# A change to a kernel

A Trainium2 kernel in raw Bass for eight cores. Each change is traced through the code before it is run; then its result is given, and at the end why.

## The inputs

From the reference program:

~~~python
kernel_name = 'mk_rec_standalone_d1_rec_r8_22a765'
~~~

The reference program's inputs, by name, type and shape, before any split over the cores:

~~~text
r_numeric_feats: float32 [1024, 13]
r_user_input: int32 [1024]
r_item_input: int32 [1024]
r_categorical_feats: int32 [1024, 26]
L0_rec_user_emb: float32 [12500, 64]
L0_rec_item_emb: float32 [12500, 64]
L0_rec_cat_tables: float32 [26, 1250, 64]
L0_rec_num_W: float32 [13, 64]
L0_rec_num_b: float32 [13, 64]
L0_rec_Wc: float32 [4, 2624, 2624]
L0_rec_bc: float32 [4, 2624]
L0_rec_W0: float32 [2624, 1024]
L0_rec_b0: float32 [1024]
L0_rec_Wh: float32 [3, 1024, 1024]
L0_rec_bh: float32 [3, 1024]
L0_rec_Wf: float32 [3648, 1]
L0_rec_bf: float32 [1]
~~~

## The kernel

This version passes the check below. Parts that the changes do not touch are left out, as marked.

~~~python
import concourse.bass as bass
from concourse import mybir
from contextlib import ExitStack
P = 128
CORES = 8
BATCH = 1024
EMB, N_NUM, N_CAT, VOCAB, N_ROWS = 64, 13, 26, 1250, 12500
D = (2 + N_NUM + N_CAT) * EMB
MLP = 1024
NF = N_CAT + 2
FULL = D // P
HALF = D - FULL * P
HT = MLP // P
NUM0, CAT0 = 2 * EMB, (2 + N_NUM) * EMB
NUM_TILES = (CAT0 - NUM0 + P - 1) // P
L3_COLS = D + 2
SLOT = 2640
RAW, HEADS = 7, 4
BANK = 512
BLOCK = 32
FW_ROWS = P - 2
DENSE_BANK, TURN_BANK = 6, 7
CROSS = [438, 438, 436, 438, 438, 436]
CROSS_L3 = [438, 438, 438, 512, 512, 288]
N_CROSS = 6
XB = 438
LOOKED_UP = [0] + list(range(CAT0, D, P))
X0_GROUPS = [(0, 4), (4, 8), (8, 12), (12, 14)]
X_GROUPS = [(4 * q, 4 * q + 4) for q in range(5)] + [(20, 21)]
H_GROUPS = [(0, 4), (4, 8)]
N_GATHERS = [8, 8, 8, 4]
class Phase:
    def __init__(self, name, weight, source, chunks, bank0, tiles, col0=0, half=None, spans=(), cuts=None, loads=None):
        self.name, self.weight, self.source, self.chunks, self.bank0 = name, weight, source, chunks, bank0
        self.cols, self.col0, self.tiles, self.half = sum(chunks), col0, tiles, half
        self.at = [sum(chunks[:c]) for c in range(len(chunks) + 1)]
        self.n_tiles, self.n_chunks = len(tiles), len(chunks)
        self.spans = [(0, len(chunks))] * (len(tiles) - len(spans)) + list(spans)
        self.first_closing = len(tiles) - max(1, len(spans))
        self.cuts, self.loads = cuts or {}, loads or {}
    def closes(self, t):
        return t >= self.first_closing
    def width(self, t):
        if t == self.half:
            return self.at[self.n_chunks // 2]
        c0, c1 = self.spans[t]
        return self.at[c1] - self.at[c0]
    def pieces(self, t):
        n, w = len(self.tiles[t]), self.width(t)
        if n > 1 and t in self.cuts:
            return [(j * w, (j + 1) * w) for j in range(n)]
        if t in self.cuts:
            ends = [self.at[c] for c in self.cuts[t]]
            return list(zip([0] + ends[:-1], ends))
        return [(0, n * w)]
    def transfers(self, t):
        return self.pieces(t) if t in self.loads else [(0, len(self.tiles[t]) * self.width(t))]
def singles(rows, first=0):
    return [[(row, first + k)] for k, row in enumerate(rows)]
NUM_ROWS = list(range(NUM0, CAT0, P))
ALL_ROWS, H_ROWS = list(range(0, D, P)), list(range(0, MLP, P))
NUM_ORDER = singles(NUM_ROWS[:5]) + [[(NUM_ROWS[6], 6)], [(NUM_ROWS[5], 5)]]
X_ORDER = singles(ALL_ROWS[:19]) + [[(ALL_ROWS[20], 20)], [(ALL_ROWS[19], 19)]]
UP = singles(LOOKED_UP)
UP_FIVES = [[s for (s,) in UP[a:b]] for a, b in ((0, 5), (5, 10), (10, 14))]
H_FOURS = [[s for (s,) in singles(H_ROWS)[a:b]] for a, b in H_GROUPS]
NUM_PAIRS = [[(NUM_ROWS[k], k), (NUM_ROWS[k + 1], k + 1)] for k in (0, 2, 4)]
L3_LAST = [s for (s,) in UP[-3:]]
L3_SPANS = [(0, 2), (2, 3), (3, 4), (4, 5), (5, 6)]
TWOS = [2, 4, 6]
PHASES = [
    Phase("NM", ("w0", 0), "num", [BANK, BANK], DENSE_BANK, NUM_PAIRS[:2] + [[(NUM_ROWS[6], 6)], NUM_PAIRS[2]], half=2),
# ... lines 73 to 79 left out
    Phase("L2", ("wc", 2), "x2", CROSS, 0, X_ORDER, half=19, cuts={20: TWOS}),
    Phase("H1a", ("wh", 1), "h1", [BANK], DENSE_BANK, H_FOURS),
    Phase("H1b", ("wh", 1), "h1", [BANK], DENSE_BANK, H_FOURS, col0=BANK),
    Phase("N3", ("w3t", 0), "num", CROSS_L3, 0, NUM_ORDER, half=5, cuts={6: TWOS}),
    Phase("H2a", ("wh", 2), "h2", [BANK], DENSE_BANK, H_FOURS),
    Phase("H2b", ("wh", 2), "h2", [BANK], TURN_BANK, H_FOURS, col0=BANK),
    Phase("L3", ("w3t", 0), "y", CROSS_L3, 0, UP[:-3] + [L3_LAST] * 5, spans=L3_SPANS,
          cuts={**{t: TWOS for t in range(4, 11)}, **{t: 0 for t in range(11, 16)}}, loads={11, 12, 13, 14, 15})]
PH = {ph.name: ph for ph in PHASES}
INSIDE = {("L1", 7): "Mb", ("L2", 7): "H0b", ("N3", 2): "H1b"}
ORDER = ["N0", "NM", "L0", "Ma", "L1", "H0a", "L2", "H1a", "N3", "H2a", "H2b", "L3"]
TILES = []
for _name in ORDER:
    for _t in range(PH[_name].n_tiles):
# ... lines 94 to 96 left out
PIECES_BEFORE, PE_BEFORE, AT_STREAM = [0], [0], [0]
# ... lines 98 to 101 left out
IN_LOADS = [i for i, (_ph, _t) in enumerate(TILES) if len(_ph.transfers(_t)) > 1]
BIAS_ROW0, _row = {}, 0
for _name, _n in (("M", 8), ("L0", 21), ("L3", 21), ("L1", 21), ("L2", 21), ("H", 24), ("wf", 8)):
    BIAS_ROW0[_name] = _row
    _row += _n
N_BIAS_ROWS = _row
L1_AT, L2_AT, H_AT = 0, 32, 64
N_HB = 8
HB = {"H0a": 0, "H0b": 1, "H1a": 2, "H1b": 3, "H2a": 4, "H2b": 5, "wf": 6}
TURNS = {("N0", 6): [("x0", 0)], ("L0", 2): [("x0", 1)], ("L0", 5): [("x0", 2)], ("L0", 8): [("x0", 3)],
         ("Ma", 2): [("x1", 0)], ("L1", 1): [("x1", 1)], ("L1", 3): [("x1", 2)], ("L1", 5): [("x1", 3)],
         ("Mb", 0): [("x1", 4)], ("L1", 8): [("x1", 5)], ("L1", 10): [("h0", 0)], ("L1", 12): [("h0", 1)],
         ("L2", 0): [("x2", 0)], ("L2", 2): [("x2", 1)], ("L2", 4): [("x2", 2)], ("L2", 6): [("x2", 3)],
         ("H0b", 0): [("x2", 4)], ("L2", 8): [("x2", 5)], ("L2", 11): [("h1", 0)], ("L2", 13): [("h1", 1)],
         ("N3", 3): [("h2", 0)], ("N3", 5): [("h2", 1)]}
PLACES = [(ph.name, t) for ph, t in TILES]
def later(at, n):
    return PLACES[PLACES.index(at) + n]
SPLIT_AFTER = {("N0", 6): 1, ("Ma", 2): 1, ("L1", 1): 1, ("L2", 0): 0, ("L2", 2): 1}
SPLITS = {later(at, SPLIT_AFTER.get(at, 2)): groups for at, groups in TURNS.items()}
SPLITS.update({("L1", 15): [("y", 0)], ("L1", 17): [("y", 1)], ("L1", 19): [("y", 2)], ("L2", 9): [("y", 3)]})
IN_TURN = [g for ph, t in TILES for g in TURNS.get((ph.name, t), [])]
X_OUT = {("Ma", 2): "L0", ("L2", 0): "L1", ("N3", 0): "L2"}
X_DONE = {"L0": 0, "L1": N_CROSS, "L2": 2 * N_CROSS}
RELU_OUT = {("L1", 1): "Ma", ("L1", 8): "Mb", ("L2", 1): "H0a", ("L2", 8): "H0b", ("H1b", 0): "H1a", ("N3", 3): "H1b"}
RELU_NO = {"Ma": 1, "Mb": 2, "H0a": 3, "H0b": 4, "H1a": 5, "H1b": 6}
BANK_AFTER = {"Mb": 1, "H1b": 5, "H2a": 6}
LOGIT_OUT = {("L3", 0): [6], ("L3", 3): [7], ("L3", 14): [0, 1], ("L3", 15): [2]}
LOGIT_AT_END = [3, 4, 5]
FW_HEADS = {("NM", 1): [("N0", 0, 6)], ("L0", 1): [("NM", 0, 2)], ("H2a", 1): [("N3", 0, 3)], ("H2b", 0): [("N3", 3, 6)]}
FW_RESTS = {("NM", 2): [("N0", 0, 6)], ("L0", 1): [("NM", 0, 2)], ("H2a", 1): [("N3", 0, 3)], ("H2b", 0): [("N3", 3, 6)]}
FW_NO = {"N0": 0, "NM": 6, "N3": 8}
NUM_PE, NUM_OUT = ("N0", 1), ("N0", 3)
BIAS_HEADS, BIAS_RESTS, V_SPLIT = ("N0", 0), ("N0", 0), ("N0", 2)
SCALE_F = ("L2", 16)
SPREAD_PE = {("L2", 12): 0, ("L2", 15): 1}
SPREAD_OUT = {("L2", 14): 0, ("L2", 17): 1}
ONES_X = ("N3", 1)
SP_BIAS_OUT, SP_FW_BIAS, SP_ROWS, SP_L3_BIAS = 12, 18, 20, 86
SMALL_AT, _col = {}, 0
for _name, _n in (("idx", NF), ("idx_c", 3 * NF), ("f", NUM_TILES * BLOCK), ("bias", P), ("ident", P), ("v", P),
                  ("marks", N_HB), ("wfc", len(LOOKED_UP)), ("f_wf", NUM_TILES)):
    SMALL_AT[_name] = (_col, _col + _n)
    _col += _n
SMALL_COLS = _col
def groups_of(kind):
    return X0_GROUPS if kind in ("x0", "y") else H_GROUPS if kind[0] == "h" else X_GROUPS
def group_holding(kind, pos):
    return [q for q, (a, b) in enumerate(groups_of(kind)) if a <= pos < b][0]
def chunk_reaching(pos):
    return [c for c in range(N_CROSS) if sum(CROSS[:c + 1]) >= min((pos + 1) * P, D)][0] + 1
def pe_after(i):
    return PE_BEFORE[i + 1]
def chunk_done(name, c):
    for i, (ph, t) in enumerate(TILES):
        if ph.name == name and ph.closes(t) and ph.spans[t][0] <= c < ph.spans[t][1]:
            return PE_BEFORE[i] + c - ph.spans[t][0] + 1
def build(nc, stream, table, small_in, fold, out):
    f32, f32r, i32 = mybir.dt.float32, mybir.dt.float32r, mybir.dt.int32
    ALU, ACT = mybir.AluOpType, mybir.ActivationFunctionType
    bias_dram = nc.dram_tensor("bias_parts", (2, N_BIAS_ROWS * P), f32, kind="Internal").ap()
    n_up = len(LOOKED_UP)
    with ExitStack() as ctx:
        def sb(name, shape, dt=f32):
            return ctx.enter_context(nc.sbuf_tensor(name, shape, dt))
        def sem(name):
            return ctx.enter_context(nc.semaphore(name))
        raw = sb("raw", [P, RAW, SLOT])
        w_lo = nc.alloc_sbuf_tensor_at("w_lo", [P, RAW, SLOT], f32r, offset=nc.sbuf_base - RAW * SLOT * 4)
        w_hi = sb("w_hi", [P, HEADS, SLOT], f32r)
        x0, x = sb("x0", [P, D]), sb("x", [P, D + HALF])
        h = sb("h", [P, MLP])
        st_hi = {"x0": sb("x0T_hi", [P, n_up, P], f32r), "x": sb("xT_hi", [P, FULL + 1, P], f32r),
                 "h": sb("hT_hi", [P, HT, P], f32r)}
        st_lo = {"x0": sb("x0T_lo", [P, n_up, P], f32r), "x": sb("xT_lo", [P, FULL + 1, P], f32r),
                 "h": sb("hT_lo", [P, HT, P], f32r)}
        small = sb("small", [P, SMALL_COLS])
        def part_of(name):
            return small[:, SMALL_AT[name][0]:SMALL_AT[name][1]]
        f_raw = part_of("f").rearrange("p (t c) -> p t c", c=BLOCK)
        f_blocks = sb("f_blocks", [P, NUM_TILES, 4, BLOCK], f32r)
        f_wf, v_raw, v = part_of("f_wf"), part_of("v"), sb("v", [P, P], f32r)
        fw_dense = st_hi["h"][:].rearrange("p t c -> p (t c)")
        fw_cross = st_hi["x"][:].rearrange("p t c -> p (t c)")
        wfh = sb("wfh", [P, MLP])
        y_tmp = wfh[:, 0:BANK]
        wfc, ident = part_of("wfc"), part_of("ident")
        num_fold, feat = h[0:N_NUM + 1, 0:N_NUM * EMB], h[0:N_NUM + 1, N_NUM * EMB:N_NUM * EMB + P]
        bias, bias_hi, bias_lo = part_of("bias"), sb("bias_hi", [P, P], f32r), sb("bias_lo", [P, P], f32r)
        rows = sb("rows", [P, BANK], f32r)
        marks, sel = part_of("marks"), sb("sel", [P, N_HB, P], f32r)
        idx, idx_ok = part_of("idx").bitcast(i32), sb("idx_ok", [P, NF], i32)
        idx_c, idx_f = part_of("idx_c").rearrange("p (k n) -> p k n", k=3), sb("idx_f", [P, 3, NF])
        part, res = sb("part", [P, 8]), sb("res", [1, P])
        one, warm = sb("one", [1, 1]), sb("warm", [1, 1])
        ps = ctx.enter_context(nc.psum_tensor("ps", [P, 8, BANK], f32))
        s_small, s_fold, s_idx_ok = sem("s_small"), sem("s_fold"), sem("s_idx_ok")
# ... lines 199 to 201 left out
        s_fw_bias, s_l3_bias, s_rows = sem("s_fw_bias"), sem("s_l3_bias"), sem("s_rows")
        s_sel, s_one = sem("s_sel"), sem("s_one")
        s_spread, s_wfh = sem("s_spread"), sem("s_wfh")
# ... lines 205 to 209 left out
        s_hi, s_lo, s_pe = sem("s_hi"), sem("s_lo"), sem("s_pe")
        kinds = ("x0", "x1", "h0", "x2", "h1", "h2")
        s_turned = {k: sem(f"s_turned_{k}") for k in kinds}
        s_head = {k: sem(f"s_head_{k}") for k in kinds + ("y",)}
        s_rest = {k: sem(f"s_rest_{k}") for k in kinds + ("y",)}
        s_fw_hi, s_fw = sem("s_fw_hi"), sem("s_fw")
        s_x, s_relu = sem("s_x"), sem("s_relu")
        s_y_sum, s_y = sem("s_y_sum"), sem("s_y")
        s_part, s_logit, s_res, s_stored = sem("s_part"), sem("s_logit"), sem("s_res"), sem("s_stored")
        s_chain = sem("s_chain")
        block = ctx.enter_context(nc.Block())
        def slot(buf, i, a, b, where=slice(0, P)):
            return buf[where, i % buf.shape[1], a:b]
        def loaded(i, piece):
            if i in IN_LOADS:
                return s_load[(i, piece)], 16
            return s_raw[i % RAW], 16 * len([j for j in range(i % RAW, i + 1, RAW) if j not in IN_LOADS])
        def stationary(kind):
            return "x0" if kind in ("x0", "y") else kind[0]
        @block.sync
        def _(sp):
            sp.dma_start(small[:], small_in).then_inc(s_small, 16)
            for i, (ph, t) in enumerate(TILES):
                if i == SP_BIAS_OUT:
                    sp.wait_ge(s_bias_split, 2)
                    for part_no, b in enumerate((bias_hi, bias_lo)):
                        sp.dma_start(bias_dram[part_no].rearrange("(p c) -> p c", c=P),
                                     b[0:N_BIAS_ROWS].bitcast(f32)).then_inc(s_bias_out, 16)
                if i == SP_FW_BIAS:
                    sp.wait_ge(s_bias_out, 32)
                    for name, fw, n in (("M", fw_dense, MLP), ("L0", fw_cross, D)):
                        r0 = BIAS_ROW0[name] * P
                        sp.dma_start(fw[FW_ROWS:P, 0:n].bitcast(f32), bias_dram[:, r0:r0 + n]).then_inc(s_fw_bias, 16)
                if i == SP_ROWS:
                    for name, p0, n, w in (("L1", L1_AT, N_CROSS, XB), ("L2", L2_AT, N_CROSS, XB), ("H", H_AT, N_HB, BANK)):
                        r0 = BIAS_ROW0[name] * P
                        for part_no in range(2):
                            sp.dma_start(rows[p0 + part_no * n:p0 + (part_no + 1) * n, 0:w].bitcast(f32),
                                         bias_dram[part_no, r0:r0 + n * w].rearrange("(c k) -> c k", k=w)
                                         ).then_inc(s_rows, 16)
                if i >= RAW:
                    sp.wait_ge(s_pe, pe_after(i - RAW))
                if i == SP_L3_BIAS:
                    r0 = BIAS_ROW0["L3"] * P
                    sp.dma_start(fw_cross[FW_ROWS:P, 0:L3_COLS].bitcast(f32), bias_dram[:, r0:r0 + L3_COLS]
                                 ).then_inc(s_l3_bias, 16)
                for n, (a, b) in enumerate(ph.transfers(t)):
                    src = stream[AT_STREAM[i] + P * a:AT_STREAM[i] + P * b].rearrange("(p c) -> p c", p=P)
                    sp.dma_start(slot(raw, i, a, b), src).then_inc(loaded(i, n)[0], 16)
            sp.wait_ge(s_res, 1)
            sp.dma_start(out.rearrange("p c -> c p"), res[:]).then_inc(s_stored, 16)
            sp.wait_ge(s_stored, 16)
        @block.gpsimd
        def _(pool):
            pool.wait_ge(s_idx_ok, 1)
            def gather(q, j, at):
                nc.gpsimd.indirect_dma_start(
                    out=x0[:, at:at + EMB], out_offset=None, in_=table,
                    in_offset=bass.IndirectOffsetOnAxis(ap=idx_ok[:, j:j + 1], axis=0)).then_inc(s_gather[q], 16)
            gather(0, N_CAT, 0)
            gather(0, N_CAT + 1, EMB)
            for j in range(N_CAT):
                gather((j + 2) // 8, j, CAT0 + j * EMB)
            pool.wait_ge(s_relu, RELU_NO["Mb"])
            for q, (a, b) in enumerate(X0_GROUPS):
                if q > 0:
                    pool.wait_ge(s_rest["y"], q)
                heads, rests = (s["x0"][:, a:b, :].rearrange("p t c -> p (t c)") for s in (st_hi, st_lo))
                nc.gpsimd.tensor_tensor(y_tmp[:, 0:(b - a) * P], heads, rests, ALU.add).then_inc(s_y_sum, 1)
        def fw_chunk(name, c):
            ph = PH[name]
            return ps[:, ph.bank0 + c, 0:ph.chunks[c]], (fw_dense if name == "NM" else fw_cross)[:, ph.at[c]:ph.at[c + 1]]
        @block.scalar
        def _(act):
            def f_heads():
                for b in (0, 2, 3):
                    ins = nc.scalar.copy(f_blocks[:, :, b, :], f_raw)
                ins.then_inc(s_f_hi, 1)
            def split_heads(kind, q):
                a, b = groups_of(kind)[q]
                if kind == "y":
                    z = y_tmp[:, 0:(b - a) * P]
                    act.wait_ge(s_y_sum, q + 1)
                    for j in range(b - a):
                        tile = z[:, j * P:(j + 1) * P]
                        ins = nc.scalar.activation(tile, tile, ACT.Copy, scale=wfc[:, a + j:a + j + 1])
                    ins.then_inc(s_y, 1)
                    act.wait_ge(s_y, q + 1)
                else:
                    z = ps[:, TURN_BANK, 0:(b - a) * P]
                    act.wait_ge(s_turned[kind], q + 1)
                nc.scalar.copy(st_hi[stationary(kind)][:, a:b, :].rearrange("p t c -> p (t c)"), z).then_inc(s_head[kind], 1)
            act.dma_start(h[0:N_NUM + 1, 0:N_NUM * EMB + P], fold).then_inc(s_fold, 16)
            act.wait_ge(s_one, 1)
            nc.scalar.activation(warm[:], one[:], ACT.Sigmoid)
            act.wait_ge(s_small, 16)
            f_heads()
            for i, (ph, t) in enumerate(TILES):
                at = (ph.name, t)
                if at == BIAS_HEADS:
                    nc.scalar.copy(bias_hi[0:N_BIAS_ROWS], bias[0:N_BIAS_ROWS]).then_inc(s_bias_split, 1)
                if at == V_SPLIT:
                    nc.scalar.copy(v[:], v_raw).then_inc(s_v_hi, 1)
                if at == NUM_OUT:
                    act.wait_ge(s_num_mm, 2)
                    nc.scalar.copy(x0[:, NUM0:NUM0 + 416], ps[:, DENSE_BANK, 0:416]).then_inc(s_num, 1)
                for name, c0, c1 in FW_HEADS.get(at, []):
                    for c in range(c0, c1):
                        z, kept = fw_chunk(name, c)
                        act.wait_ge(s_pe, chunk_done(name, c))
                        nc.scalar.copy(kept[0:FW_ROWS], z[0:FW_ROWS]).then_inc(s_fw_hi, 1)
                if at in RELU_OUT:
                    name = RELU_OUT[at]
                    col0 = PH[name].col0
                    act.wait_ge(s_pe, chunk_done(name, 0))
                    nc.scalar.activation(h[:, col0:col0 + BANK], ps[:, DENSE_BANK, :], ACT.Relu).then_inc(s_relu, 1)
                for kind, q in SPLITS.get(at, []):
                    split_heads(kind, q)
                if at == SCALE_F:
                    act.wait_ge(s_f_scaled, 1)
                    f_heads()
                if at in SPREAD_OUT:
                    c = SPREAD_OUT[at]
                    act.wait_ge(s_rest["y"], len(X0_GROUPS))
                    act.wait_ge(s_spread, c + 1)
                    nc.scalar.copy(wfh[:, c * BANK:(c + 1) * BANK], ps[:, DENSE_BANK, :]).then_inc(s_wfh, 1)
                if i >= HEADS:
                    act.wait_ge(s_pe, pe_after(i - HEADS))
                n_loaded = 0
                for n, (a, b) in enumerate(ph.pieces(t)):
                    if n == 0 or i in IN_LOADS:
                        act.wait_ge(*loaded(i, n))
                    nc.scalar.copy(slot(w_hi, i, a, b), slot(raw, i, a, b)).then_inc(s_hi, 1)
            act.wait_ge(s_logit, 1)
            nc.scalar.activation(res[:], ps[0:1, DENSE_BANK, 0:P], ACT.Sigmoid).then_inc(s_res, 1)
        @block.vector
        def _(dve):
            n_chain = [0]
            def link(ins):
                n_chain[0] += 1
                ins.then_inc(s_chain, 1)
                dve.wait_ge(s_chain, n_chain[0])
            def f_rests(times):
                dve.wait_ge(s_f_hi, times)
                nc.vector.tensor_tensor(f_blocks[:, :, 1, :], f_raw, f_blocks[:, :, 0, :], ALU.subtract
                                        ).then_inc(s_f, 1)
            def split_rests(kind, q):
                a, b = groups_of(kind)[q]
                z = ps[:, TURN_BANK, 0:(b - a) * P] if kind != "y" else y_tmp[:, 0:(b - a) * P]
                heads, rests = (s[stationary(kind)][:, a:b, :].rearrange("p t c -> p (t c)") for s in (st_hi, st_lo))
                dve.wait_ge(s_head[kind], q + 1)
                nc.vector.tensor_tensor(rests, z, heads, ALU.subtract).then_inc(s_rest[kind], 1)
            def x_read_out(layer, c):
                a, b = PH[layer].at[c], PH[layer].at[c + 1]
                z = ps[:, c, 0:b - a]
                dve.wait_ge(s_pe, chunk_done(layer, c))
                if layer == "L0":
                    dve.wait_ge(s_num, 2)
                if c == N_CROSS - 1 and layer != "L2":
                    nc.vector.scalar_tensor_tensor(x[:, D:D + HALF], z[:, b - a - HALF:], 1.0, x0[:, D - HALF:D],
                                                   ALU.add, ALU.mult)
                nc.vector.scalar_tensor_tensor(x[:, a:b], z, 1.0, x0[:, a:b], ALU.add, ALU.mult).then_inc(s_x, 1)
            def dense_logit(name):
                ph = PH[name]
                w = wfh[:, ph.col0:ph.col0 + BANK]
                k = N_CROSS + ph.col0 // BANK
                dve.wait_ge(s_wfh, 2)
                dve.wait_ge(s_pe, chunk_done(name, 0))
                nc.vector.scalar_tensor_tensor(w, ps[:, ph.bank0, :], 0.0, w, ALU.max, ALU.mult,
                                               accum_out=part[:, k:k + 1]).then_inc(s_part, 1)
            def cross_logit(c):
                ph = PH["L3"]
                a, b = ph.at[c], ph.at[c + 1]
                if c == 0:
                    dve.wait_ge(s_x, 3 * N_CROSS)
                dve.wait_ge(s_pe, chunk_done("L3", c))
                nc.vector.scalar_tensor_tensor(x[:, a:b], ps[:, c, 0:b - a], 1.0, x[:, a:b],
                                               ALU.mult, ALU.mult, accum_out=part[:, c:c + 1]).then_inc(s_part, 1)
            nc.vector.memset(one[:], 1.0).then_inc(s_one, 1)
            dve.wait_ge(s_small, 16)
            size, top, base = (idx_c[:, k] for k in range(3))
            n, wrap, at_row = (idx_f[:, k] for k in range(3))
# ... lines 392 to 394 left out
            link(nc.vector.scalar_tensor_tensor(n, at_row, 0.0, top, ALU.max, ALU.min))
            nc.vector.tensor_tensor(idx_ok[:], n, base, ALU.add).then_inc(s_idx_ok, 1)
            f_rests(1)
            for i, (ph, t) in enumerate(TILES):
                at = (ph.name, t)
                if at == BIAS_RESTS:
                    dve.wait_ge(s_bias_split, 1)
                    nc.vector.tensor_tensor(bias_lo[0:N_BIAS_ROWS], bias[0:N_BIAS_ROWS], bias_hi[0:N_BIAS_ROWS],
                                            ALU.subtract).then_inc(s_bias_split, 1)
                    nc.vector.tensor_copy(sel[:], marks.unsqueeze(2).to_broadcast([P, N_HB, P])).then_inc(s_sel, 1)
                if at == V_SPLIT:
                    dve.wait_ge(s_v_hi, 1)
                    v_rest = v[3 * BLOCK:FW_ROWS]
                    nc.vector.tensor_tensor(v_rest, v_raw[3 * BLOCK:FW_ROWS], v_rest, ALU.subtract).then_inc(s_v, 1)
                if at == NUM_OUT:
                    dve.wait_ge(s_num_mm, 2)
                    nc.vector.tensor_copy(x0[:, NUM0 + 416:CAT0], ps[:, TURN_BANK, 0:416]).then_inc(s_num, 1)
                for name, c0, c1 in FW_RESTS.get(at, []):
                    for c in range(c0, c1):
                        z, kept = fw_chunk(name, c)
                        block2 = slice(2 * BLOCK, 3 * BLOCK)
                        dve.wait_ge(s_fw_hi, FW_NO[name] + c + 1)
                        nc.vector.tensor_tensor(kept[block2], z[block2], kept[block2], ALU.subtract).then_inc(s_fw, 1)
                if at in X_OUT:
                    for c in range(N_CROSS):
# ... lines 420 to 422 left out
                if at == SCALE_F:
                    nc.vector.tensor_tensor(f_raw, f_raw, f_wf.unsqueeze(2).to_broadcast(
                        [P, NUM_TILES, BLOCK]), ALU.mult).then_inc(s_f_scaled, 1)
                    f_rests(2)
                if at == ONES_X:
                    nc.vector.memset(x[:, D:L3_COLS], 1.0)
                for c in LOGIT_OUT.get(at, []):
                    if c >= N_CROSS:
                        dense_logit("H2a" if c == N_CROSS else "H2b")
                    else:
                        cross_logit(c)
                for n, (a, b) in enumerate(ph.pieces(t)):
                    dve.wait_ge(s_hi, PIECES_BEFORE[i] + n + 1)
                    nc.vector.tensor_tensor(slot(w_lo, i, a, b), slot(raw, i, a, b), slot(w_hi, i, a, b),
                                            ALU.subtract).then_inc(s_lo, 1)
            for c in LOGIT_AT_END:
                cross_logit(c)
        @block.tensor
        def _(pe):
            def transposes(kind, q):
                a, b = groups_of(kind)[q]
                before = IN_TURN.index((kind, q)) - 1
                if before < 0:
                    pe.wait_ge(s_num, 2)
                    pe.wait_ge(s_small, 16)
                elif (kind, q) == ("x0", 1):
                    pe.wait_ge(s_fw, FW_NO["NM"] + 2)
                else:
                    pe.wait_ge(s_rest[IN_TURN[before][0]], IN_TURN[before][1] + 1)
                if kind == "x0":
                    pe.wait_ge(s_gather[q], 16 * N_GATHERS[q])
                elif kind[0] == "x":
                    pe.wait_ge(s_x, X_DONE["L0" if kind == "x1" else "L1"] + chunk_reaching(b - 1))
                else:
                    pe.wait_ge(s_relu, 2 * int(kind[1]) + q + 1)
                src = {"x0": x0, "x1": x, "x2": x}.get(kind, h)
                for j, pos in enumerate(range(a, b)):
                    col = LOOKED_UP[pos] if kind == "x0" else pos * P
                    mm = nc.tensor.transpose(ps[:, TURN_BANK, j * P:(j + 1) * P], src[:, col:col + P], ident)
                mm.then_inc(s_turned[kind], 1)
            def bias_rows(ph, c, p0, n, mark, start):
                k = slice(p0, p0 + 2 * n)
                w = ph.chunks[c]
                return nc.tensor.matmul(ps[:, ph.bank0 + c, 0:w], sel[k, mark, :], rows[k, 0:w], start=start, stop=False,
                                        skip_group_check=not start)
            for i, (ph, t) in enumerate(TILES):
                at = (ph.name, t)
                if at == NUM_PE:
                    pe.wait_ge(s_fold, 16)
                    for c in range(2):
                        nc.tensor.matmul(ps[:, DENSE_BANK + c, 0:416], feat, num_fold[:, c * 416:(c + 1) * 416],
                                         start=True, stop=True).then_inc(s_num_mm, 1)
                for kind, q in TURNS.get(at, []):
                    transposes(kind, q)
                if at in SPREAD_PE:
                    c = SPREAD_PE[at]
                    pe.wait_ge(s_relu, RELU_NO["H0b"])
                    if c > 0:
                        pe.wait_ge(s_wfh, c)
                    k = slice(H_AT, H_AT + 2 * N_HB)
                    nc.tensor.matmul(ps[:, DENSE_BANK, :], sel[k, HB["wf"] + c, :], rows[k], start=True, stop=True
# ... lines 484 to 494 left out
                def product(c, st, pos, moving, off, start=False, stop=False):
                    a, n = off + ph.at[c], ph.chunks[c]
                    where = slice(0, P)
                    if half:
                        where = slice(0, HALF) if c < middle else slice(HALF, P)
                        a -= ph.at[middle] if c >= middle else 0
                    return nc.tensor.matmul(ps[:, ph.bank0 + c, 0:n], st[where, pos, :], moving[where, a:a + n],
                                            start=start, stop=stop, skip_group_check=ph.name in ("L1", "L2"))
                def piece_with(c, off):
                    a = off + ph.at[c]
                    if half and c >= middle:
                        a -= ph.at[middle]
                    return PIECES_BEFORE[i] + 1 + [n for n, (_, b) in enumerate(ph.pieces(t)) if a < b][0]
# ... lines 508 to 515 left out
                if opens and ph.source[0] == "h":
# ... lines 517 to 524 left out
                    elif ph.name == "H2b":
                        pe.wait_ge(s_rest["h2"], len(H_GROUPS))
                    else:
                        pe.wait_ge(s_relu, BANK_AFTER[ph.name])
                    bias_rows(ph, 0, H_AT, N_HB, HB[ph.name], True)
                    first = False
                if opens and ph.name == "NM":
                    pe.wait_ge(s_num, 2)
                    pe.wait_ge(s_rest["x0"], 1)
                if opens and ph.name in ("Ma", "Mb"):
                    pe.wait_ge(s_v, 1)
                    pe.wait_ge(s_fw_bias, 32)
                    if ph.name == "Ma":
                        pe.wait_ge(s_fw, FW_NO["NM"] + 2)
                    if ph.name == "Mb":
                        pe.wait_ge(s_relu, BANK_AFTER["Mb"])
                    nc.tensor.matmul(ps[:, DENSE_BANK, :], v[:], fw_dense[:, ph.col0:ph.col0 + BANK], start=True, stop=False)
                    first = False
                if at == ("L0", ph.n_tiles - 1) or (opens and ph.name == "L3"):
                    pe.wait_ge(s_v, 1)
                    if ph.name == "L0":
                        pe.wait_ge(s_fw_bias, 32)
                    else:
                        pe.wait_ge(s_l3_bias, 16)
                    for c in range(N_CROSS):
                        if ph.name == "L3":
                            pe.wait_ge(s_fw, FW_NO["N3"] + c + 1)
                        nc.tensor.matmul(ps[:, c, 0:ph.chunks[c]], v[:], fw_cross[:, ph.at[c]:ph.at[c + 1]],
                                         start=ph.name == "L3", stop=False)
                    first = False
                if num:
                    pe.wait_ge(s_f, 2 if ph.name == "N3" else 1)
                else:
                    pe.wait_ge(s_rest[ph.source], max(group_holding(ph.source, pos) for pos, _ in slabs) + 1)
                if ph.closes(t):
                    steps = [(c, j) for c in chunks for j in range(len(slabs))]
                    if ph.spans[t] != (0, ph.n_chunks):
                        steps = [(c, j) for j in range(len(slabs)) for c in chunks]
                    for c, j in steps:
# ... lines 564 to 568 left out
                        mm = product(c, hi, pos, rests, off, stop=(j == len(slabs) - 1))
                        if j == len(slabs) - 1:
                            mm.then_inc(s_pe, 1)
                    continue
                for j, (pos, off) in enumerate(slabs):
                    for c in chunks:
                        pe.wait_ge(s_hi, piece_with(c, off))
                        if first and j == 0 and ph.name == "L0":
                            pe.wait_ge(s_fw, FW_NO["N0"] + c + 1)
                        if first and j == 0 and ph.name == "N3":
                            pe.wait_ge(s_x, X_DONE["L2"] + c + 1)
                        product(c, hi, pos, heads, off, start=(first and j == 0))
                    if lo is not None:
                        for c in chunks:
                            product(c, lo, pos, heads, off)
                for pos, off in slabs:
                    for c in chunks:
                        pe.wait_ge(s_lo, piece_with(c, off))
                        mm = product(c, hi, pos, rests, off)
                mm.then_inc(s_pe, 1)
            for k in list(range(N_CROSS, 8)) + list(range(N_CROSS)):
                pe.wait_ge(s_part, k - N_CROSS + 1 if k >= N_CROSS else k + 3)
                mm = nc.tensor.matmul(ps[0:1, DENSE_BANK, 0:P], part[:, k:k + 1], ident, start=(k == N_CROSS),
                                      stop=(k == N_CROSS - 1))
            mm.then_inc(s_logit, 1)
def kernel(**inputs):
    import numpy as np
# ... lines 596 to 599 left out
    f4 = np.float32
    wf = v["Wf"][:, 0]
    w3t = np.zeros((1, D, L3_COLS), f4)
# ... lines 603 to 606 left out
    for ph, t in TILES:
# ... lines 608 to 620 left out
    bias = np.zeros((N_BIAS_ROWS, P), f4)
    def place(name, b, shift=0):
        at = BIAS_ROW0[name] * P + shift
        bias.reshape(-1)[at:at + b.size] = b
# ... lines 625 to 627 left out
    at = PH["L1"].at
# ... lines 629 to 633 left out
    marks = np.zeros((P, N_HB), f4)
# ... lines 635 to 642 left out
    v_in = np.zeros((4, BLOCK, BATCH), f4)
    v_in[:, :N_NUM + 1] = feats
    v_in = v_in.reshape(P, BATCH)
    v_in[FW_ROWS:] = 1
    n_rows = N_NUM * EMB
    f_in, f_scale = np.zeros((NUM_TILES * P, BLOCK), f4), np.ones(NUM_TILES * P, f4)
    for j in range(N_NUM):
        f_in[j * EMB:(j + 1) * EMB, j] = v["num_W"][j]
# ... lines 651 to 655 left out
    idx = np.concatenate([v["categorical_feats"], v["user_input"][:, None], v["item_input"][:, None]], axis=1)
# ... lines 657 to 666 left out
    for core in range(CORES):
        mine = slice(core * P, (core + 1) * P)
        small = np.zeros((P, SMALL_COLS), f4)
        own = {"idx": np.ascontiguousarray(idx[mine].astype(np.int32)).view(f4), "v": v_in[:, mine]}
        for name, a in {**fixed, **own}.items():
            small[:, SMALL_AT[name][0]:SMALL_AT[name][1]] = a
        maps.append({"stream": stream, "table": np.ascontiguousarray(table), "small_in": small,
                     "fold": np.concatenate([fold, feats[:, mine]], axis=1)})
    nc = bacc.Bacc("TRN2", target_bir_lowering=False, num_devices=CORES)
    aps = [nc.dram_tensor(k, a.shape, mybir.dt.from_np(a.dtype), kind="ExternalInput").ap()
           for k, a in maps[0].items()]
    o = nc.dram_tensor("prob", (P, 1), mybir.dt.float32, kind="ExternalOutput").ap()
# ... lines 679 to 682 left out
~~~

## The check

Each version is built for the chip and then run in the instruction-level simulator with its race detector on. The run must end, and the outputs must be finite and agree with the reference within bounds. A version can fail by a data race, a semaphore race, a deadlock, NaN or inf, wrong values, a read of memory that it has not written, or a refusal by the build. The simulator fills memory that was never written with NaN and refuses most reads of bytes that still belong to an earlier tile.

## Change 1, to the kernel above

~~~diff
--- before.py
+++ after.py
@@ -65,8 +65,9 @@
 UP_FIVES = [[s for (s,) in UP[a:b]] for a, b in ((0, 5), (5, 10), (10, 14))]
 H_FOURS = [[s for (s,) in singles(H_ROWS)[a:b]] for a, b in H_GROUPS]
 NUM_PAIRS = [[(NUM_ROWS[k], k), (NUM_ROWS[k + 1], k + 1)] for k in (0, 2, 4)]
-L3_LAST = [s for (s,) in UP[-3:]]
-L3_SPANS = [(0, 2), (2, 3), (3, 4), (4, 5), (5, 6)]
+N3_LAST = [(NUM_ROWS[k], k) for k in (3, 4, 5)]
+N3_SPANS = [(0, 2), (2, 3), (3, 4), (4, 5), (5, 6)]
+N3_TILES = [[(NUM_ROWS[k], k)] for k in (0, 1, 6, 2)] + [N3_LAST] * len(N3_SPANS)
 TWOS = [2, 4, 6]
 PHASES = [
     Phase("NM", ("w0", 0), "num", [BANK, BANK], DENSE_BANK, NUM_PAIRS[:2] + [[(NUM_ROWS[6], 6)], NUM_PAIRS[2]], half=2),
@@ -80,14 +81,14 @@
     Phase("L2", ("wc", 2), "x2", CROSS, 0, X_ORDER, half=19, cuts={20: TWOS}),
     Phase("H1a", ("wh", 1), "h1", [BANK], DENSE_BANK, H_FOURS),
     Phase("H1b", ("wh", 1), "h1", [BANK], DENSE_BANK, H_FOURS, col0=BANK),
-    Phase("N3", ("w3t", 0), "num", CROSS_L3, 0, NUM_ORDER, half=5, cuts={6: TWOS}),
     Phase("H2a", ("wh", 2), "h2", [BANK], DENSE_BANK, H_FOURS),
     Phase("H2b", ("wh", 2), "h2", [BANK], TURN_BANK, H_FOURS, col0=BANK),
-    Phase("L3", ("w3t", 0), "y", CROSS_L3, 0, UP[:-3] + [L3_LAST] * 5, spans=L3_SPANS,
-          cuts={**{t: TWOS for t in range(4, 11)}, **{t: 0 for t in range(11, 16)}}, loads={11, 12, 13, 14, 15})]
+    Phase("L3", ("w3t", 0), "y", CROSS_L3, 0, UP, cuts={13: TWOS}),
+    Phase("N3", ("w3t", 0), "num", CROSS_L3, 0, N3_TILES, half=2, spans=N3_SPANS,
+          cuts={0: TWOS, 1: TWOS, 3: TWOS, 4: 0, 5: 0, 6: 0, 7: 0, 8: 0}, loads={4, 5, 6, 7, 8})]
 PH = {ph.name: ph for ph in PHASES}
-INSIDE = {("L1", 7): "Mb", ("L2", 7): "H0b", ("N3", 2): "H1b"}
-ORDER = ["N0", "NM", "L0", "Ma", "L1", "H0a", "L2", "H1a", "N3", "H2a", "H2b", "L3"]
+INSIDE = {("L1", 7): "Mb", ("L2", 7): "H0b", ("L3", 2): "H1b"}
+ORDER = ["N0", "NM", "L0", "Ma", "L1", "H0a", "L2", "H1a", "L3", "H2a", "H2b", "N3"]
 TILES = []
 for _name in ORDER:
     for _t in range(PH[_name].n_tiles):
@@ -113,7 +114,7 @@
          ("Mb", 0): [("x1", 4)], ("L1", 8): [("x1", 5)], ("L1", 10): [("h0", 0)], ("L1", 12): [("h0", 1)],
          ("L2", 0): [("x2", 0)], ("L2", 2): [("x2", 1)], ("L2", 4): [("x2", 2)], ("L2", 6): [("x2", 3)],
          ("H0b", 0): [("x2", 4)], ("L2", 8): [("x2", 5)], ("L2", 11): [("h1", 0)], ("L2", 13): [("h1", 1)],
-         ("N3", 3): [("h2", 0)], ("N3", 5): [("h2", 1)]}
+         ("L3", 4): [("h2", 0)], ("L3", 6): [("h2", 1)]}
 PLACES = [(ph.name, t) for ph, t in TILES]
 def later(at, n):
     return PLACES[PLACES.index(at) + n]
@@ -121,26 +122,33 @@
 SPLITS = {later(at, SPLIT_AFTER.get(at, 2)): groups for at, groups in TURNS.items()}
 SPLITS.update({("L1", 15): [("y", 0)], ("L1", 17): [("y", 1)], ("L1", 19): [("y", 2)], ("L2", 9): [("y", 3)]})
 IN_TURN = [g for ph, t in TILES for g in TURNS.get((ph.name, t), [])]
-X_OUT = {("Ma", 2): "L0", ("L2", 0): "L1", ("N3", 0): "L2"}
+X_OUT = {("Ma", 2): "L0", ("L2", 0): "L1", ("L3", 0): "L2"}
 X_DONE = {"L0": 0, "L1": N_CROSS, "L2": 2 * N_CROSS}
-RELU_OUT = {("L1", 1): "Ma", ("L1", 8): "Mb", ("L2", 1): "H0a", ("L2", 8): "H0b", ("H1b", 0): "H1a", ("N3", 3): "H1b"}
+RELU_OUT = {("L1", 1): "Ma", ("L1", 8): "Mb", ("L2", 1): "H0a", ("L2", 8): "H0b", ("H1b", 0): "H1a", ("L3", 3): "H1b"}
 RELU_NO = {"Ma": 1, "Mb": 2, "H0a": 3, "H0b": 4, "H1a": 5, "H1b": 6}
 BANK_AFTER = {"Mb": 1, "H1b": 5, "H2a": 6}
-LOGIT_OUT = {("L3", 0): [6], ("L3", 3): [7], ("L3", 14): [0, 1], ("L3", 15): [2]}
-LOGIT_AT_END = [3, 4, 5]
-FW_HEADS = {("NM", 1): [("N0", 0, 6)], ("L0", 1): [("NM", 0, 2)], ("H2a", 1): [("N3", 0, 3)], ("H2b", 0): [("N3", 3, 6)]}
-FW_RESTS = {("NM", 2): [("N0", 0, 6)], ("L0", 1): [("NM", 0, 2)], ("H2a", 1): [("N3", 0, 3)], ("H2b", 0): [("N3", 3, 6)]}
-FW_NO = {"N0": 0, "NM": 6, "N3": 8}
+LOGIT_OUT = {("H2a", 1): [("L3", 0), ("L3", 1), ("L3", 2)], ("H2b", 0): [("L3", 3), ("L3", 4), ("L3", 5)],
+             ("N3", 0): [("H2a", 0)], ("N3", 2): [("H2b", 0)],
+             ("N3", 7): [("N3", 0), ("N3", 1)], ("N3", 8): [("N3", 2)], "end": [("N3", 3), ("N3", 4), ("N3", 5)]}
+LOGITS = [part for parts in LOGIT_OUT.values() for part in parts]
+FW_HEADS = {("NM", 1): [("N0", 0, 6)], ("L0", 1): [("NM", 0, 2)]}
+FW_RESTS = {("NM", 2): [("N0", 0, 6)], ("L0", 1): [("NM", 0, 2)]}
+FW_NO = {"N0": 0, "NM": 6}
+FW_PLAIN = {("N3", 6): [0, 1], ("N3", 7): [2], ("N3", 8): [3], "end": [4, 5]}
+V_FW = {("N3", 5): [0, 1], ("N3", 6): [2], ("N3", 7): [3], ("N3", 8): [4, 5]}
+EARLY_SUMS = ("N3", 4)
+V_ROWS = 2 * BLOCK + 1
+EARLY = len([part for part in LOGITS if part[0] != "N3"])
 NUM_PE, NUM_OUT = ("N0", 1), ("N0", 3)
 BIAS_HEADS, BIAS_RESTS, V_SPLIT = ("N0", 0), ("N0", 0), ("N0", 2)
 SCALE_F = ("L2", 16)
 SPREAD_PE = {("L2", 12): 0, ("L2", 15): 1}
 SPREAD_OUT = {("L2", 14): 0, ("L2", 17): 1}
-ONES_X = ("N3", 1)
-SP_BIAS_OUT, SP_FW_BIAS, SP_ROWS, SP_L3_BIAS = 12, 18, 20, 86
+ONES_X = ("L3", 2)
+SP_BIAS_OUT, SP_FW_BIAS, SP_ROWS, SP_L3_BIAS = 12, 18, 20, PLACES.index(("L3", 8))
 SMALL_AT, _col = {}, 0
 for _name, _n in (("idx", NF), ("idx_c", 3 * NF), ("f", NUM_TILES * BLOCK), ("bias", P), ("ident", P), ("v", P),
-                  ("marks", N_HB), ("wfc", len(LOOKED_UP)), ("f_wf", NUM_TILES)):
+                  ("v_plain", P), ("marks", N_HB), ("wfc", len(LOOKED_UP)), ("f_wf", NUM_TILES)):
     SMALL_AT[_name] = (_col, _col + _n)
     _col += _n
 SMALL_COLS = _col
@@ -169,9 +177,11 @@
         raw = sb("raw", [P, RAW, SLOT])
         w_lo = nc.alloc_sbuf_tensor_at("w_lo", [P, RAW, SLOT], f32r, offset=nc.sbuf_base - RAW * SLOT * 4)
         w_hi = sb("w_hi", [P, HEADS, SLOT], f32r)
-        x0, x = sb("x0", [P, D]), sb("x", [P, D + HALF])
+        x0, x = sb("x0", [P, L3_COLS]), sb("x", [P, D + HALF])
         h = sb("h", [P, MLP])
-        st_hi = {"x0": sb("x0T_hi", [P, n_up, P], f32r), "x": sb("xT_hi", [P, FULL + 1, P], f32r),
+        xT_hi = sb("xT_hi", [P, FULL + 1, P], f32r)
+        fw_plain = nc.alloc_sbuf_tensor_at("fw_plain", [P, (FULL + 1) * P], f32, offset=nc.sbuf_base - (FULL + 1) * P * 4)
+        st_hi = {"x0": sb("x0T_hi", [P, n_up, P], f32r), "x": xT_hi,
                  "h": sb("hT_hi", [P, HT, P], f32r)}
         st_lo = {"x0": sb("x0T_lo", [P, n_up, P], f32r), "x": sb("xT_lo", [P, FULL + 1, P], f32r),
                  "h": sb("hT_lo", [P, HT, P], f32r)}
@@ -180,7 +190,7 @@
             return small[:, SMALL_AT[name][0]:SMALL_AT[name][1]]
         f_raw = part_of("f").rearrange("p (t c) -> p t c", c=BLOCK)
         f_blocks = sb("f_blocks", [P, NUM_TILES, 4, BLOCK], f32r)
-        f_wf, v_raw, v = part_of("f_wf"), part_of("v"), sb("v", [P, P], f32r)
+        f_wf, v_raw, v_plain, v = part_of("f_wf"), part_of("v"), part_of("v_plain"), sb("v", [P, P], f32r)
         fw_dense = st_hi["h"][:].rearrange("p t c -> p (t c)")
         fw_cross = st_hi["x"][:].rearrange("p t c -> p (t c)")
         wfh = sb("wfh", [P, MLP])
@@ -192,7 +202,7 @@
         marks, sel = part_of("marks"), sb("sel", [P, N_HB, P], f32r)
         idx, idx_ok = part_of("idx").bitcast(i32), sb("idx_ok", [P, NF], i32)
         idx_c, idx_f = part_of("idx_c").rearrange("p (k n) -> p k n", k=3), sb("idx_f", [P, 3, NF])
-        part, res = sb("part", [P, 8]), sb("res", [1, P])
+        part, res = sb("part", [P, len(LOGITS)]), sb("res", [1, P])
         one, warm = sb("one", [1, 1]), sb("warm", [1, 1])
         ps = ctx.enter_context(nc.psum_tensor("ps", [P, 8, BANK], f32))
         s_small, s_fold, s_idx_ok = sem("s_small"), sem("s_fold"), sem("s_idx_ok")
@@ -212,7 +222,7 @@
         s_turned = {k: sem(f"s_turned_{k}") for k in kinds}
         s_head = {k: sem(f"s_head_{k}") for k in kinds + ("y",)}
         s_rest = {k: sem(f"s_rest_{k}") for k in kinds + ("y",)}
-        s_fw_hi, s_fw = sem("s_fw_hi"), sem("s_fw")
+        s_fw_hi, s_fw, s_fw_plain, s_z = sem("s_fw_hi"), sem("s_fw"), sem("s_fw_plain"), sem("s_z")
         s_x, s_relu = sem("s_x"), sem("s_relu")
         s_y_sum, s_y = sem("s_y_sum"), sem("s_y")
         s_part, s_logit, s_res, s_stored = sem("s_part"), sem("s_logit"), sem("s_res"), sem("s_stored")
@@ -250,9 +260,10 @@
                 if i >= RAW:
                     sp.wait_ge(s_pe, pe_after(i - RAW))
                 if i == SP_L3_BIAS:
-                    r0 = BIAS_ROW0["L3"] * P
-                    sp.dma_start(fw_cross[FW_ROWS:P, 0:L3_COLS].bitcast(f32), bias_dram[:, r0:r0 + L3_COLS]
-                                 ).then_inc(s_l3_bias, 16)
+                    r0, n = BIAS_ROW0["L3"], BIAS_ROW0["L1"] - BIAS_ROW0["L3"]
+                    sp.dma_start(fw_plain[V_ROWS - 1:V_ROWS].rearrange("o (r c) -> o r c", c=P),
+                                 small_in[r0:r0 + n, SMALL_AT["bias"][0]:SMALL_AT["bias"][1]].rearrange(
+                                     "(o r) c -> o r c", o=1)).then_inc(s_l3_bias, 16)
                 for n, (a, b) in enumerate(ph.transfers(t)):
                     src = stream[AT_STREAM[i] + P * a:AT_STREAM[i] + P * b].rearrange("(p c) -> p c", p=P)
                     sp.dma_start(slot(raw, i, a, b), src).then_inc(loaded(i, n)[0], 16)
@@ -299,6 +310,10 @@
                     z = ps[:, TURN_BANK, 0:(b - a) * P]
                     act.wait_ge(s_turned[kind], q + 1)
                 nc.scalar.copy(st_hi[stationary(kind)][:, a:b, :].rearrange("p t c -> p (t c)"), z).then_inc(s_head[kind], 1)
+            def fw_copy(c):
+                a, b = PH["N3"].at[c], PH["N3"].at[c + 1]
+                act.wait_ge(s_pe, chunk_done("N3", c))
+                nc.scalar.copy(fw_plain[0:2 * BLOCK, a:b], ps[0:2 * BLOCK, c, 0:b - a]).then_inc(s_fw_plain, 1)
             act.dma_start(h[0:N_NUM + 1, 0:N_NUM * EMB + P], fold).then_inc(s_fold, 16)
             act.wait_ge(s_one, 1)
             nc.scalar.activation(warm[:], one[:], ACT.Sigmoid)
@@ -318,6 +333,8 @@
                         z, kept = fw_chunk(name, c)
                         act.wait_ge(s_pe, chunk_done(name, c))
                         nc.scalar.copy(kept[0:FW_ROWS], z[0:FW_ROWS]).then_inc(s_fw_hi, 1)
+                for c in FW_PLAIN.get(at, []):
+                    fw_copy(c)
                 if at in RELU_OUT:
                     name = RELU_OUT[at]
                     col0 = PH[name].col0
@@ -340,6 +357,8 @@
                     if n == 0 or i in IN_LOADS:
                         act.wait_ge(*loaded(i, n))
                     nc.scalar.copy(slot(w_hi, i, a, b), slot(raw, i, a, b)).then_inc(s_hi, 1)
+            for c in FW_PLAIN["end"]:
+                fw_copy(c)
             act.wait_ge(s_logit, 1)
             nc.scalar.activation(res[:], ps[0:1, DENSE_BANK, 0:P], ACT.Sigmoid).then_inc(s_res, 1)
         @block.vector
@@ -369,22 +388,22 @@
                     nc.vector.scalar_tensor_tensor(x[:, D:D + HALF], z[:, b - a - HALF:], 1.0, x0[:, D - HALF:D],
                                                    ALU.add, ALU.mult)
                 nc.vector.scalar_tensor_tensor(x[:, a:b], z, 1.0, x0[:, a:b], ALU.add, ALU.mult).then_inc(s_x, 1)
-            def dense_logit(name):
+            def logit(name, c):
                 ph = PH[name]
-                w = wfh[:, ph.col0:ph.col0 + BANK]
-                k = N_CROSS + ph.col0 // BANK
-                dve.wait_ge(s_wfh, 2)
-                dve.wait_ge(s_pe, chunk_done(name, 0))
-                nc.vector.scalar_tensor_tensor(w, ps[:, ph.bank0, :], 0.0, w, ALU.max, ALU.mult,
-                                               accum_out=part[:, k:k + 1]).then_inc(s_part, 1)
-            def cross_logit(c):
-                ph = PH["L3"]
-                a, b = ph.at[c], ph.at[c + 1]
-                if c == 0:
-                    dve.wait_ge(s_x, 3 * N_CROSS)
-                dve.wait_ge(s_pe, chunk_done("L3", c))
-                nc.vector.scalar_tensor_tensor(x[:, a:b], ps[:, c, 0:b - a], 1.0, x[:, a:b],
-                                               ALU.mult, ALU.mult, accum_out=part[:, c:c + 1]).then_inc(s_part, 1)
+                z, total = ps[:, ph.bank0 + c, 0:ph.chunks[c]], part[:, LOGITS.index((name, c)):LOGITS.index((name, c)) + 1]
+                if name == "N3":
+                    dve.wait_ge(s_z, c + 1)
+                else:
+                    dve.wait_ge(s_pe, chunk_done(name, c))
+                if name in ("H2a", "H2b"):
+                    dve.wait_ge(s_wfh, 2)
+                    w = wfh[:, ph.col0:ph.col0 + BANK]
+                    nc.vector.scalar_tensor_tensor(w, z, 0.0, w, ALU.max, ALU.mult, accum_out=total
+                                                   ).then_inc(s_part, 1)
+                else:
+                    spent, last = (x0 if name == "L3" else x)[:, ph.at[c]:ph.at[c + 1]], x[:, ph.at[c]:ph.at[c + 1]]
+                    nc.vector.scalar_tensor_tensor(spent, z, 1.0, last, ALU.mult, ALU.mult, accum_out=total
+                                                   ).then_inc(s_part, 1)
             nc.vector.memset(one[:], 1.0).then_inc(s_one, 1)
             dve.wait_ge(s_small, 16)
             size, top, base = (idx_c[:, k] for k in range(3))
@@ -426,17 +445,14 @@
                     f_rests(2)
                 if at == ONES_X:
                     nc.vector.memset(x[:, D:L3_COLS], 1.0)
-                for c in LOGIT_OUT.get(at, []):
-                    if c >= N_CROSS:
-                        dense_logit("H2a" if c == N_CROSS else "H2b")
-                    else:
-                        cross_logit(c)
+                for name, c in LOGIT_OUT.get(at, []):
+                    logit(name, c)
                 for n, (a, b) in enumerate(ph.pieces(t)):
                     dve.wait_ge(s_hi, PIECES_BEFORE[i] + n + 1)
                     nc.vector.tensor_tensor(slot(w_lo, i, a, b), slot(raw, i, a, b), slot(w_hi, i, a, b),
                                             ALU.subtract).then_inc(s_lo, 1)
-            for c in LOGIT_AT_END:
-                cross_logit(c)
+            for name, c in LOGIT_OUT["end"]:
+                logit(name, c)
         @block.tensor
         def _(pe):
             def transposes(kind, q):
@@ -465,8 +481,22 @@
                 w = ph.chunks[c]
                 return nc.tensor.matmul(ps[:, ph.bank0 + c, 0:w], sel[k, mark, :], rows[k, 0:w], start=start, stop=False,
                                         skip_group_check=not start)
+            def v_fw(c):
+                n = PH["N3"].chunks[c]
+                pe.wait_ge(s_l3_bias, 16)
+                pe.wait_ge(s_fw_plain, c + 1)
+                nc.tensor.matmul(ps[:, c, 0:n], v_plain[0:V_ROWS], fw_plain[0:V_ROWS, PH["N3"].at[c]:PH["N3"].at[c + 1]],
+                                 start=True, stop=True).then_inc(s_z, 1)
+            def total(k):
+                pe.wait_ge(s_part, k + 1)
+                return nc.tensor.matmul(ps[0:1, DENSE_BANK, 0:P], part[:, k:k + 1], ident, start=(k == 0),
+                                        stop=(k == len(LOGITS) - 1))
             for i, (ph, t) in enumerate(TILES):
                 at = (ph.name, t)
+                if at == EARLY_SUMS:
+                    pe.wait_ge(s_part, EARLY)
+                    for k in range(EARLY):
+                        total(k)
                 if at == NUM_PE:
                     pe.wait_ge(s_fold, 16)
                     for c in range(2):
@@ -540,18 +570,12 @@
                         pe.wait_ge(s_relu, BANK_AFTER["Mb"])
                     nc.tensor.matmul(ps[:, DENSE_BANK, :], v[:], fw_dense[:, ph.col0:ph.col0 + BANK], start=True, stop=False)
                     first = False
-                if at == ("L0", ph.n_tiles - 1) or (opens and ph.name == "L3"):
+                if at == ("L0", ph.n_tiles - 1):
                     pe.wait_ge(s_v, 1)
-                    if ph.name == "L0":
-                        pe.wait_ge(s_fw_bias, 32)
-                    else:
-                        pe.wait_ge(s_l3_bias, 16)
+                    pe.wait_ge(s_fw_bias, 32)
                     for c in range(N_CROSS):
-                        if ph.name == "L3":
-                            pe.wait_ge(s_fw, FW_NO["N3"] + c + 1)
                         nc.tensor.matmul(ps[:, c, 0:ph.chunks[c]], v[:], fw_cross[:, ph.at[c]:ph.at[c + 1]],
-                                         start=ph.name == "L3", stop=False)
-                    first = False
+                                         start=False, stop=False)
                 if num:
                     pe.wait_ge(s_f, 2 if ph.name == "N3" else 1)
                 else:
@@ -569,14 +593,18 @@
                         mm = product(c, hi, pos, rests, off, stop=(j == len(slabs) - 1))
                         if j == len(slabs) - 1:
                             mm.then_inc(s_pe, 1)
+                    for c in V_FW.get(at, []):
+                        v_fw(c)
                     continue
                 for j, (pos, off) in enumerate(slabs):
                     for c in chunks:
                         pe.wait_ge(s_hi, piece_with(c, off))
                         if first and j == 0 and ph.name == "L0":
                             pe.wait_ge(s_fw, FW_NO["N0"] + c + 1)
+                        if first and j == 0 and ph.name == "L3":
+                            pe.wait_ge(s_x, X_DONE["L2"] + c + 1)
                         if first and j == 0 and ph.name == "N3":
-                            pe.wait_ge(s_x, X_DONE["L2"] + c + 1)
+                            pe.wait_ge(s_part, LOGITS.index(("L3", c)) + 1)
                         product(c, hi, pos, heads, off, start=(first and j == 0))
                     if lo is not None:
                         for c in chunks:
@@ -586,10 +614,8 @@
                         pe.wait_ge(s_lo, piece_with(c, off))
                         mm = product(c, hi, pos, rests, off)
                 mm.then_inc(s_pe, 1)
-            for k in list(range(N_CROSS, 8)) + list(range(N_CROSS)):
-                pe.wait_ge(s_part, k - N_CROSS + 1 if k >= N_CROSS else k + 3)
-                mm = nc.tensor.matmul(ps[0:1, DENSE_BANK, 0:P], part[:, k:k + 1], ident, start=(k == N_CROSS),
-                                      stop=(k == N_CROSS - 1))
+            for k in range(EARLY, len(LOGITS)):
+                mm = total(k)
             mm.then_inc(s_logit, 1)
 def kernel(**inputs):
     import numpy as np
@@ -644,6 +670,9 @@
     v_in[:, :N_NUM + 1] = feats
     v_in = v_in.reshape(P, BATCH)
     v_in[FW_ROWS:] = 1
+    v_plain = v_in.copy()
+    v_plain[2 * BLOCK:] = 0
+    v_plain[V_ROWS - 1] = 1
     n_rows = N_NUM * EMB
     f_in, f_scale = np.zeros((NUM_TILES * P, BLOCK), f4), np.ones(NUM_TILES * P, f4)
     for j in range(N_NUM):
@@ -667,7 +696,7 @@
     for core in range(CORES):
         mine = slice(core * P, (core + 1) * P)
         small = np.zeros((P, SMALL_COLS), f4)
-        own = {"idx": np.ascontiguousarray(idx[mine].astype(np.int32)).view(f4), "v": v_in[:, mine]}
+        own = {"idx": np.ascontiguousarray(idx[mine].astype(np.int32)).view(f4), "v": v_in[:, mine], "v_plain": v_plain[:, mine]}
         for name, a in {**fixed, **own}.items():
             small[:, SMALL_AT[name][0]:SMALL_AT[name][1]] = a
         maps.append({"stream": stream, "table": np.ascontiguousarray(table), "small_in": small,
~~~

### Trace

1. The diff, hunk by hunk.
- `N3_LAST`, `N3_SPANS` and `N3_TILES` replace the L3 tail: nine N3 tiles.
- `PHASES`, `INSIDE`, `ORDER`: L3 moves ahead of H2a/H2b with one closing tile. N3 goes last with five closing tiles.
- `TURNS`, `X_OUT`, `RELU_OUT`, `ONES_X`: places renamed to L3.
- `LOGIT_OUT`/`LOGITS`: 14 partial sums. `FW_PLAIN`, `V_FW`, `EARLY_SUMS` are new.
- `SP_L3_BIAS` becomes L3 tile 8. `v_plain` is added to `small`.
- `x0` widens to 2626 columns. `fw_plain` aliases `xT_hi`. `part` has 14 columns.
- Semaphores `s_fw_plain` and `s_z` are added.
- SP: the L3 bias goes to row 64 of `fw_plain`, from `small_in`.
- ACT: `fw_copy`. DVE: `logit`. PE: `v_fw`, `total`, early sums, changed opening waits.
- Host: `v_plain` is built and passed.

2. Shapes of N3. `NUM_ROWS` is 128, 256, ..., 896, seven entries; entry 6 has 64 rows. Tiles are k = 0, 1, 6, 2, then five times (3, 4, 5). `half=2` names the tile holding k = 6, so it fits. `spans` pads four (0,6) entries, and `first_closing` is 9 − 5 = 4. Widths are 876, 438, 512, 512, 288. Three slabs of 876 give 2628, below `SLOT` 2640. The half tile's width is `at[3]` = 1314, and its second half needs 512+512+288 = 1312. It fits.

3. L3 has 14 tiles and empty spans, so `first_closing` is 13, and every chunk closes there. `cuts={13: TWOS}` cuts at 876, 1826 and 2626. Its opening v-matmul with `start=ph.name == "L3"` is gone, so does anything still open the banks? `product(..., start=(first and j == 0))` does, as `first = False` also went from that branch. The definition of `first` is left out. The bank wait is now `pe.wait_ge(s_x, X_DONE["L2"] + c + 1)`, 13 to 18, so DVE has read L2 out of bank c.

4. The removed `dve.wait_ge(s_x, 3 * N_CROSS)` protected the read of `x` in the logit. L3's logit waits `s_pe` at `chunk_done("L3", c)`, which PE raises only after passing `s_x` up to 18. Those x writes are therefore complete. The `ONES_X` memset carries no increment; DVE's queue is strict FIFO, later `s_lo` increments for L3 tiles follow it, and PE waits on those before L3 closes. Columns 2624 and 2625 are thus written well before chunk 5.

5. Does `spent` for L3 harm anyone? It writes `x0[:, at[c]:at[c+1]]`, up to 2626, hence the wider `x0`. The last `x0` reader is DVE's L2 read-out at ("L3",0); PE's `x0` transposes and the gathers precede L0. `x` itself survives for N3. One PSUM input per instruction, the other in SBUF: legal.

6. Order of `s_part`. DVE's walk meets ("H2a",1): L3 0-2; ("H2b",0): L3 3-5; ("N3",0): H2a; ("N3",2): H2b; ("N3",7): N3 0, 1; ("N3",8): N3 2; end: 3-5. Dict order is the same, so part k raises `s_part` to k+1. N3's opening on PE waits `LOGITS.index(("L3", c)) + 1`, 1 to 6, so bank c has been read. `EARLY` is 8.

7. Bank 6. `pe.wait_ge(s_part, EARLY)` comes before the totals; part 7 is H2a's, so DVE has finished reading bank 6. `total(0)` has `start`, later ones add. Only banks 0-5 get other matmuls until the last total. The group remains intact.

8. `fw_plain`'s address: `sbuf_base` − 21·128·4 = 10752 bytes, immediately after `xT_hi` of the same size, as `w_lo` is placed over `raw`. Who still reads `xT_hi`? L2's products last. The bias DMA at L3 tile 8 follows `pe_after(i - RAW)`; seven places back lies past L2, even with H1b's two tiles inside L3. ACT's `fw_copy` waits N3 chunks, far later. PE's matmuls complete in program order, by the Trainium skill's tensor page, so L2's reads are over.

9. The bias row: `BIAS_ROW0` L3 = 29, L1 = 50, so n = 21. Destination [1,21,128] and source [1,21,128]; width 2688 covers 2626. `v_fw` reads rows 0:65: 0-63 from ACT, 64 from DMA under `s_l3_bias` 16. No byte is left unwritten. FP32 operands with K = 65, partition start 0 and N ≤ 512 are legal.

10. Value. Rows 0-31 of N3's PSUM come from f heads, 32-63 from f rests (`f_blocks` 0 and 1). Both are multiplied by weight heads and rests. `v_plain` keeps the two copies of feats plus a one at row 64. The sum is v·(f·W)+bias in fp32, times `x`; L3's part is y·W times `x`. Adding both gives the former logit. In N3, blocks 2 and 3 (PSUM rows 64-127) served the old split correction only, and `fw_copy` does not read them.

11. Could the N3 tail wait in a circle? PE closes tile 4 (chunks 0, 1) and tile 5 (chunk 2), then `v_fw(0)` needs ACT at ("N3",6), whose copy needs only tile 4. `v_fw(2)` after tile 6 needs ACT at 7, chunk 2 from tile 5. `v_fw(3)` after 7 needs ACT at 8, chunk 3 from tile 6. `v_fw(4)`, `(5)` after 8 need ACT's end. DVE at tile 7 waits `s_z` 2, raised after PE's tile 5; DVE at 8 waits 3, raised after tile 6, whose `s_lo` it has already produced. Each wait points backwards.

12. Bank use in that tail: ACT reads bank c after its closing matmul; `v_fw` rewrites it after `s_fw_plain` c+1; DVE reads after `s_z` c+1. ACT, PE and DVE never share a bank at once. Each of these semaphores has one engine incrementing in order.

13. h2: the transposes at L3 4 and 6 wait `s_relu` 5 and 6, which ACT raises at ("H1b",0) and ("L3",3). Splits fall at L3 6 and 8. H2a needs `s_relu` 6 and H2b `s_rest["h2"]` 2. All are met before L3 ends. The insertion lines for `INSIDE` and the opening waits for H1a are left out.

14. Space: summing `raw` 73920, `w_hi` 42240, `x0` 10504, `x` 10752, `h` 4096, stationaries 44032, `small` 3508 and the rest 16384 gives about 205.4 thousand bytes of about 212,800. Over 7 KB is free.

15. No fault emerges on the printed lines. The riskiest access is the write of `fw_plain` over `xT_hi`; `sp.wait_ge(s_pe, pe_after(i - RAW))` and the `chunk_done("N3", c)` wait close it. Left-out lines on stream packing and closing steps remain the uncertainty. The forecast is a pass.

Verdict before the run: it passes the check (chance of passing: 84 in 100).

### Result

The version passed the check. It also gave the right result on a Trainium2 chip.

## Why change 1 passed

A near version failed with a data race:

~~~text
RaceCondition: Single-core race (core 0)
WRITE(h) without proper synchronization with prior op WRITE(h) which is DVE instruction #177, but this WRITE is only synchronized with DVE instructions through #173.
Prior Instruction I-1231 : DVE TensorScalarPtr wait:S[s_pe]>=116 out=[dt.float32@h_set:[[1024, 128], [1, 438]], dt.float32@part_set:[[14, 128], [1, 1]]] in=[dt.float32@ps_set:[[4096, 128], [1, 438]], 1, dt.float32@x_set:[[2688, 128], [1, 438]]] op0=AluOpType.mult reverse0=False op1=AluOpType.mult reverse1=False apply_transpose=False is_tensor_scalar_addr=False is_scalar_tensor_tensor=True is_tensor_tensor_scan=False negate_second_output=False  update:S[s_part]++1
[cut]
~~~

From that version to this one:

~~~diff
--- before.py
+++ after.py
@@ -86,5 +86,5 @@
     Phase("L3", ("w3t", 0), "y", CROSS_L3, 0, UP, cuts={13: TWOS}),
     Phase("N3", ("w3t", 0), "num", CROSS_L3, 0, N3_TILES, half=2, spans=N3_SPANS,
-          cuts={t: 0 for t in range(4, 9)}, loads={4, 5, 6, 7, 8})]
+          cuts={0: TWOS, 1: TWOS, 3: TWOS, 4: 0, 5: 0, 6: 0, 7: 0, 8: 0}, loads={4, 5, 6, 7, 8})]
 PH = {ph.name: ph for ph in PHASES}
 INSIDE = {("L1", 7): "Mb", ("L2", 7): "H0b", ("L3", 2): "H1b"}
@@ -178,5 +178,5 @@
         w_lo = nc.alloc_sbuf_tensor_at("w_lo", [P, RAW, SLOT], f32r, offset=nc.sbuf_base - RAW * SLOT * 4)
         w_hi = sb("w_hi", [P, HEADS, SLOT], f32r)
-        x0, x = sb("x0", [P, D]), sb("x", [P, D + HALF])
+        x0, x = sb("x0", [P, L3_COLS]), sb("x", [P, D + HALF])
         h = sb("h", [P, MLP])
         xT_hi = sb("xT_hi", [P, FULL + 1, P], f32r)
@@ -399,9 +399,10 @@
                     dve.wait_ge(s_wfh, 2)
                     w = wfh[:, ph.col0:ph.col0 + BANK]
-                    nc.vector.scalar_tensor_tensor(h[:, 0:BANK], z, 0.0, w, ALU.max, ALU.mult, accum_out=total
+                    nc.vector.scalar_tensor_tensor(w, z, 0.0, w, ALU.max, ALU.mult, accum_out=total
                                                    ).then_inc(s_part, 1)
                 else:
-                    nc.vector.scalar_tensor_tensor(h[:, 0:ph.chunks[c]], z, 1.0, x[:, ph.at[c]:ph.at[c + 1]], ALU.mult,
-                                                   ALU.mult, accum_out=total).then_inc(s_part, 1)
+                    spent, last = (x0 if name == "L3" else x)[:, ph.at[c]:ph.at[c + 1]], x[:, ph.at[c]:ph.at[c + 1]]
+                    nc.vector.scalar_tensor_tensor(spent, z, 1.0, last, ALU.mult, ALU.mult, accum_out=total
+                                                   ).then_inc(s_part, 1)
             nc.vector.memset(one[:], 1.0).then_inc(s_one, 1)
             dve.wait_ge(s_small, 16)
~~~

The easiest place to break is the output that `logit` discards. `scalar_tensor_tensor` needs a destination although only `accum_out` counts. Here every call has its own: L3 chunk c writes `x0[:, ph.at[c]:ph.at[c + 1]]`, N3 chunk c overwrites the `x` columns it reads, and H2a and H2b use separate halves of `wfh`. `x` must survive L3 because N3 multiplies by it again, so L3 spends `x0`, widened to `L3_COLS` since the last slice ends at 2626. The last `x0` reader, the L2 read-out, is DVE's own.

The near version sent all fourteen outputs to `h` from column 0. Its message reports two writes of `h`. The earlier, DVE #177, is a 438-wide product with `x` waiting on `s_pe`, so an L3 chunk (N3 waits on `s_z`). The later writer is not printed, but on the printed lines only logits write `h` after the last `Relu`, at ("L3", 3), so it is another logit, likely the next. It was ordered only through #173, as no DVE wait covers #177.

The diff also cuts N3 tiles 0, 1 and 3 into more pieces, which touches no write of `h`.

The rule is the message's: two DVE writes of the same columns of one buffer need an ordering. The Trainium skill says a DRAIN does not make same-engine read-after-write safe. The earlier kernel wrote `x[:, a:b]` and `w` in place, also disjoint. The near version on a chip: not run.

The trace in hindsight. No step weighs two logits' discarded outputs against each other. Step 5 came closest: it quotes the per-chunk slice but asks only about readers, and step 15 names `fw_plain` as the riskiest access.

Two false statements, both harmless. Step 5: "PE's `x0` transposes and the gathers precede L0"; `TURNS` puts x0 groups 1, 2 and 3 at L0 tiles 2, 5 and 8, still before the L3 logits. Step 7: "part 7 is H2a's"; counted as in step 6, H2a is 6 and H2b is 7, and the wait for 8 covers both.

Steps 3, 10 and 13 rest partly on left-out lines (`first`, the head and rest products, the insertion of H1b). The pass settles these for the simulator, and the chip run gave the right result.

To carry over. When a reduction moves to new tiles, check where each unused elementwise output lands: successive Vector instructions writing one scratch range need disjoint columns, or between them a wait that covers the earlier write or an explicit drain, even if nobody reads it.
